# A change to a kernel

A Trainium2 kernel in Tile for eight cores. Each change is traced through the code before it is run; then its result is given, and at the end why.

## The inputs

From the reference program:

~~~python
kernel_name = 'mk_seq_preln_d1_jaxref_r8_8492e7'
~~~

The reference program's inputs, by name, type and shape, before any split over the cores:

~~~text
L0_attn_x: bfloat16 [2, 1024, 128]
L0_attn_h_filter: bfloat16 [4, 128]
L0_attn_g_filter: bfloat16 [4, 128]
L0_attn_h_synth: bfloat16 [4, 128]
L0_attn_g_synth: bfloat16 [4, 128]
L0_attn_norm_gamma: bfloat16 [128]
L0_attn_norm_beta: bfloat16 [128]
L0_ffn_gate_w: bfloat16 [16, 128]
L0_ffn_up_w: bfloat16 [16, 512, 128]
L0_ffn_up_b: bfloat16 [16, 512]
L0_ffn_gw: bfloat16 [16, 512, 128]
L0_ffn_gb: bfloat16 [16, 512]
L0_ffn_down_w: bfloat16 [16, 128, 512]
L0_ffn_down_b: bfloat16 [16, 128]
L0_ffn_sh_gate_w: bfloat16 [256, 128]
L0_ffn_sh_up_w: bfloat16 [256, 128]
L0_ffn_sh_down_w: bfloat16 [128, 256]
~~~

## The kernel

This version passes the check below. Parts that the changes do not touch are left out, as marked.

~~~python
import concourse.bass as bass
from concourse import mybir
F32 = mybir.dt.float32
F16 = mybir.dt.float16
BF16 = mybir.dt.bfloat16
I32 = mybir.dt.int32
ALU = mybir.AluOpType
ACT = mybir.ActivationFunctionType
G8 = [list(range(8))]
LN_EPS = 1e-5
ATT_EPS = 1e-6
CAP = 256
WARM = dict(wa=8, wb=0, wd=1, we=1, wf=2, wg=2, wi=6, wk=4, wl=1, ws0=1, ws1=5, ws2=4, wq=3, wp=3)
NPASS = 3
BIG = 4096
def input_shard_spec():
    e8 = ("core_a", "core_b", "hbm")
    return {
        "L0_attn_x": ("core_a", None, None),
        "L0_ffn_gate_w": (e8, None),
        "L0_ffn_up_w": (e8, None, None),
        "L0_ffn_up_b": (e8, None),
        "L0_ffn_gw": (e8, None, None),
        "L0_ffn_gb": (e8, None),
        "L0_ffn_down_w": (e8, None, None),
        "L0_ffn_down_b": (e8, None),
    }
def kernel(tc, ins, outs):
    nc = tc.nc
    with tc.manual_schedule():
        _body(tc, nc, ins, outs[0])
def _body(tc, nc, ins, out):
    V, S, P, T = nc.vector, nc.scalar, nc.gpsimd, nc.tensor
    x = ins["L0_attn_x"]
    ds = bass.ds
    with (
        tc.sbuf_pool(name="cst", bufs=1) as cp,
        tc.sbuf_pool(name="wrk", bufs=1) as wp,
        tc.psum_pool(name="ps", bufs=1) as pp,
    ):
        def ct(shape, dt, name):
            return cp.tile(shape, dt, name=name)
        def wt(shape, dt, name):
            return wp.tile(shape, dt, name=name)
        def ps1(shape, name, dt=F32):
            return pp.tile(shape, dt, name=name, tag="one", bufs=4)
        x2 = x[0, :, :]
        xt = ct([128, 4, 2, 128], BF16, "xt")
        xh = ct([64, 4, 128], BF16, "xh")
        V.memset(xh[:], 0.0)
        dz = ct([128, 512], BF16, "dz")
        V.memset(dz[:], 0.0)
        def warm(key, full):
            n = full.shape[-1]
            for i in range(WARM.get(key, 0)):
                T.matmul(full, lhsT=dz[:, 0:128], rhs=dz[:, 0:n], start=True, stop=True)
        wat = ps1([128, 512], "wat")
        warm("wa", wat[:])
        nc.sync.dma_start(out=xt[:], in_=x2.rearrange("(q p j) c -> p q j c", q=4, j=2))
        nc.sync.dma_start(out=xh[0:8, 1:4, :], in_=x2[0:768, :].rearrange("(q r) c -> r q c", r=256)[248:256])
# ... lines 61 to 69 left out
        uw = ct([128, 2, 4, 128], BF16, "uw")
        gw = ct([128, 2, 4, 128], BF16, "gw")
        dw = ct([128, 2, 512], BF16, "dw")
        nc.sync.dma_start(out=gw[:], in_=ins["L0_ffn_gw"][:, :, :].rearrange("e (t f) d -> f e t d", f=128))
        nc.sync.dma_start(out=uw[:], in_=ins["L0_ffn_up_w"][:, :, :].rearrange("e (t f) d -> f e t d", f=128))
        nc.sync.dma_start(out=dw[:], in_=ins["L0_ffn_down_w"][:, :, :].rearrange("e d f -> d e f"))
        gwr = ct([2, 128], BF16, "gwr")
        nc.sync.dma_start(out=gwr[:], in_=ins["L0_ffn_gate_w"][:, :])
        gam = ct([128, 128], BF16, "gam")
        bet = ct([128, 128], BF16, "bet")
        nc.sync.dma_start(out=bet[:], in_=ins["L0_attn_norm_beta"][:].partition_broadcast(128))
        nc.sync.dma_start(out=gam[:], in_=ins["L0_attn_norm_gamma"][:].partition_broadcast(128))
        brow = ct([16, 128], BF16, "brow")
        nc.sync.dma_start(out=brow[0:8, :], in_=ins["L0_ffn_gb"][:, :].rearrange("e (t f) -> (e t) f", f=128))
        nc.sync.dma_start(out=brow[8:16, :], in_=ins["L0_ffn_up_b"][:, :].rearrange("e (t f) -> (e t) f", f=128))
        shg = ct([128, 2, 128], BF16, "shg")
        shu = ct([128, 2, 128], BF16, "shu")
# ... lines 87 to 89 left out
        nc.sync.dma_start(out=shd[:], in_=ins["L0_ffn_sh_down_w"][:, :])
        def iota(shape, pattern, name, dt=F32, base=0, cm=0):
            t_ = ct(shape, dt, name)
            P.iota(t_[:], pattern=pattern, base=base, channel_multiplier=cm, allow_small_or_imprecise_dtypes=True)
            return t_
        irow = iota([128, 128], [[1, 128]], "irow")
        pcol = iota([128, 1], [[0, 1]], "pcol", cm=1)
        pi = iota([128, 2], [[0, 2]], "pi", dt=I32, cm=1)
# ... lines 98 to 102 left out
        pid = nc.partition_id()
# ... lines 104 to 106 left out
        idb = ct([128, 128], BF16, "idb")
        V.tensor_scalar(out=idb[:], in0=irow[:], scalar1=pcol[:], scalar2=None, op0=ALU.is_equal)
        V.tensor_scalar(out=idh[:], in0=irow[:], scalar1=pcol[:], scalar2=None, op0=ALU.is_equal)
        pi8 = ct([128, 2], I32, "pi8")
        V.tensor_scalar(out=pi8[:, 0:1], in0=pi[:, 0:1], scalar1=3, scalar2=None, op0=ALU.logical_shift_right)
        V.tensor_scalar(out=pi8[:, 1:2], in0=pi[:, 0:1], scalar1=63, scalar2=None, op0=ALU.bitwise_and)
# ... lines 113 to 130 left out
        mv1 = wt([128, 3, 2], F32, "mv1")
        V.memset(mv1[:], 0.0)
        kvc = wt([128, 10], F32, "kvc")
        V.memset(kvc[:, 9:10], 0.0)
        P.memset(db[:], 0.0)
        nc.sync.dma_start(out=db[0:1, :], in_=ins["L0_ffn_down_b"][:, :].rearrange("e d -> (e d)").unsqueeze(0))
        hTa = ct([128, 8, 256], F16, "hTa")
        hNa = ct([128, 8, 256], F16, "hNa")
        eoa = [ct([128, 8, 128], F16, "eoa%d" % i) for i in range(4)]
        posd = nc.dram_tensor("posd", [8, 4, 128], F16, kind="Internal")
        posd = posd[:, :, :]
        fall = ct([128, 8, 2, 128], BF16, "fall")
        kva = ct([128, 8, 10], F32, "kva")
        xo = xt[:, ds(q, 1), :, :].rearrange("p a j c -> p (a j) c")
        xhq = xh[:, ds(q, 1), :].rearrange("p a c -> p (a c)")
        mkw = ct([128, 136], F32, "mkw")
        P.tensor_copy(mkw[:], msk1[:, ds(q * 128, 136)])
        mk2 = ct([128, 67], F32, "mk2")
        P.tensor_copy(mk2[:], msk3[:, ds(q * 64, 67)])
        st1 = wt([128, 3, 6], F32, "st1")
        for j in range(2):
# ... lines 152 to 156 left out
        V.bn_stats(out=st1[0:64, 2, :], in_=xhq)
        V.bn_aggr(out=mv1[0:64, 2, :], in_=st1[0:64, 2, :])
# ... lines 159 to 163 left out
        D = ct([128, 18, 128], F16, "D")
# ... lines 165 to 175 left out
        P.tensor_scalar(out=D[:, 3, :], in0=idh[:], scalar1=fT[:, 3:4], scalar2=None, op0=ALU.mult)
        V.tensor_scalar(out=xnh[:], in0=xhq, scalar1=mv1[0:64, 2, 0:1], scalar2=rs1[0:64, 2:3], op0=ALU.subtract, op1=ALU.mult)
# ... lines 178 to 186 left out
        DH = [D[:, k, :] for k in range(4)]
        DG = [D[:, 4 + k, :] for k in range(4)]
        DHS = [D[:, 8 + k, :] for k in range(5)]
        DGS = [D[:, 13 + k, :] for k in range(5)]
# ... lines 191 to 197 left out
        V.tensor_tensor(out=fS[:, :, 3:5], in0=f2[:, :, 0:3:2], in1=f2[:, :, 1:4:2], op=ALU.add)
        V.tensor_tensor(out=fS[:, :, 1:2], in0=f2[:, :, 1:2], in1=f2[:, :, 2:3], op=ALU.add)
        V.tensor_copy(fS[:, :, 0:3:2], f2[:, :, 0:4:3])
        l1s = wt([128, 136], F16, "l1s")
        V.tensor_tensor(out=l1s[:], in0=l1p, in1=mkw[:], op=ALU.mult)
# ... lines 203 to 215 left out
        warm("wf", kvf[:])
        def mkD(i, eng):
            if eng is S:
                S.mul(D[:, 8 + i, :], idh[:], fS[:, i // 5, i % 5:i % 5 + 1])
            else:
                V.tensor_scalar(out=D[:, 8 + i, :], in0=idh[:], scalar1=fS[:, i // 5, i % 5:i % 5 + 1], scalar2=None, op0=ALU.mult)
# ... lines 222 to 225 left out
        S.activation(reN[:], ltN, ACT.Relu)
        S.copy(vN[:, 0:128], ltN)
        qN = wt([64, 128], F16, "qN")
        V.scalar_tensor_tensor(out=qN[:], in0=exN[:], scalar=1.0, in1=reN[:], op0=ALU.min, op1=ALU.add)
        bmask = ct([128, 128], F32, "bmask")
        V.tensor_scalar(out=bmask[:], in0=i8[:].rearrange("p a b -> p (a b)"), scalar1=pf8[:, 0:1],
                        scalar2=1.0 / 256, op0=ALU.is_equal, op1=ALU.mult)
        T.matmul(kvp, lhsT=qN[:], rhs=vN[:, 0:129], start=True, stop=True)
        kvb = wt([128, 128], F32, "kvb")
        V.tensor_tensor(out=kvb[:], in0=kvp[:, 0:128], in1=bmask[:], op=ALU.mult)
        S.copy(kvc[:, 8:9], kvp[:, 128:129])
        V.tensor_reduce(out=kvc[:, 0:8], in_=kvb[:].rearrange("p (a b) -> p b a", b=8), axis=mybir.AxisListType.X, op=ALU.add)
        with (
            tc.collective(replica_groups=G8, shared_outs=[kva[:], hTa[:], hNa[:], eoa[0][:], eoa[1][:], eoa[2][:], eoa[3][:], posd, fall[:]], sems=11) as cc,
        ):
            s_kv, s_hT, s_hN, s_pos, s_e0, s_e1, s_e2, s_e3, s_f0, s_f1, s_f2 = cc.sems
            s_eo = (s_e0, s_e1, s_e2, s_e3)
            cc.remote_dma_broadcast_einops(kva[:], kvc[:], remote_sem=s_kv, repeat="R p f -> S p R f")
            xob = wt([128, 2, 128], F32, "xob")
            P.tensor_tensor(out=xob[:], in0=xo, in1=bet[:].unsqueeze(1).broadcast_to([128, 2, 128]), op=ALU.add)
            zx = ct([128, 4, 9], F16, "zx")
            P.memset(zx[:], 0.0)
# ... lines 248 to 254 left out
            itab = ct([128, 256], F16, "itab")
            P.iota(itab[:], pattern=[[1, 256]], base=0, channel_multiplier=0, allow_small_or_imprecise_dtypes=True)
            itab2 = ct([128, 256, 2], F16, "itab2")
            P.iota(itab2[:], pattern=[[1, 256], [0, 2]], base=0, channel_multiplier=0, allow_small_or_imprecise_dtypes=True)
            itab4 = ct([128, 256, 4], F16, "itab4")
            P.iota(itab4[:], pattern=[[1, 256], [0, 4]], base=0, channel_multiplier=0, allow_small_or_imprecise_dtypes=True)
            with tc.psum_pool(name="pw", bufs=1) as pw:
                gps = pw.tile([128, 18], BF16, name="gps", tag="w", bufs=2)
                h1p = ps1([128, 130], "h1p")
                for k in range(4):
                    T.matmul(h1p[:], lhsT=DG[k], rhs=xnT[:, ds(5 + k, 130, 2)], start=(k == 0), stop=(k == 3))
                h2p = ps1([128, 67], "h2p")
                for k in range(4):
                    T.matmul(h2p[:], lhsT=DG[k], rhs=l1s[:, ds(k, 67, 2)], start=(k == 0), stop=(k == 3))
                T.transpose(gps[:, 0:2], gwr[:], idb[0:2, 0:2])
                T.transpose(gps[:, 2:18], brow[:], idb[0:16, 0:16])
                lwf = [ps1([128, 512], "lw%d" % i) for i in range(2)]
                lw = [f_[:, 0:65] for f_ in lwf]
                reT = wt([128, 67], F32, "reT")
                V.tensor_scalar(out=reT[:], in0=ltT[:], scalar1=0.0, scalar2=None, op0=ALU.max)
                exT = wt([128, 67], F32, "exT")
                S.activation(exT[:], ltT[:], ACT.Exp)
                wN = ct([128, 2], F16, "wN")
                V.tensor_copy(wN[:], gps[:, 0:2])
                wsq = wt([128, 2], F16, "wsq")
                V.tensor_tensor(out=wsq[:], in0=wN[:], in1=wN[:], op=ALU.mult)
                nps = ps1([128, 1], "nps")
                for e in range(2):
                    T.matmul(nps[:], lhsT=wsq[:, e:e + 1].broadcast_to([128, 128]), rhs=onesh[:, 0:1], start=(e == 0), stop=(e == 1))
                bnd = wt([128, 1], F32, "bnd")
                warm("wg", lwf[0][:])
                qT = wt([128, 67], F16, "qT")
                V.scalar_tensor_tensor(out=qT[:], in0=exT[:], scalar=1.0, in1=reT[:], op0=ALU.min, op1=ALU.add)
# ... lines 288 to 292 left out
                V.tensor_tensor(out=h1s[:], in0=h1p[:], in1=mkw[:, 2:132], op=ALU.mult)
                gwT = ct([128, 2, 512], BF16, "gwT")
                uwT = ct([128, 2, 512], BF16, "uwT")
                dwT = ct([128, 2, 512], BF16, "dwT")
                shT = ct([128, 512], BF16, "shT")
                shdT = ct([128, 256], BF16, "shdT")
                def wtrans(dst, srcs, name):
                    pt_ = pw.tile([128, 512], BF16, name=name, tag="w", bufs=2)
                    for i, s_ in enumerate(srcs):
                        T.transpose(pt_[:, 128 * i:128 * i + 128], s_, idb[:])
                    S.copy(dst, pt_[:, 0:128 * len(srcs)])
                S.activation(bnd[:], nps[:], ACT.Ln, scale=128 * 1.05, bias=epst[:, 1:2])
                S.activation(bnd[:], bnd[:], ACT.Exp, scale=0.5)
                gsb = ct([128, 18], F32, "gsb")
                V.tensor_copy(gsb[:], gps[:])
                cc.wait_inc(s_kv, 16, acquire=[kva[:]])
                kvs = wt([128, 9], F32, "kvs")
                V.tensor_reduce(out=kvs[:], in_=kva[:, ds(b4 * 4, 4), 0:9].rearrange("p r f -> p f r"), axis=mybir.AxisListType.X, op=ALU.add)
                zm = wt([128, 128], F16, "zm")
                V.tensor_scalar(out=zm[:], in0=bmask[:], scalar1=kvs[:, 8:9], scalar2=None, op0=ALU.mult)
                kvm = wt([128, 128], F16, "kvm")
                V.scalar_tensor_tensor(out=kvm[:].rearrange("p (a b) -> p a b", b=8), in0=bmask[:].rearrange("p (a b) -> p a b", b=8), scalar=256.0,
                                       in1=kvs[:, 0:8].unsqueeze(1).broadcast_to([128, 16, 8]), op0=ALU.mult, op1=ALU.mult)
                lo = [pw.tile([128, 128], F32, name="lo%d" % i, tag="lo%d" % i, bufs=1) for i in range(2)]
                taps1 = (((3, 0), (4, 1)), ((0, 0), (1, 1), (2, 2)))
                for par in range(2):
                    for i, (c, o) in enumerate(taps1[par]):
                        T.matmul(lw[par], lhsT=DGS[c], rhs=h2s[:, o:o + 65], start=(i == 0), stop=False)
                den = ps1([128, 67], "den")
                num = ps1([128, 67], "num")
                T.matmul(den[:], lhsT=zm[:], rhs=qT[:], start=True, stop=True)
# ... lines 324 to 327 left out
                for par in range(2):
                    T.matmul(lo[par][:], lhsT=xnT[:, ds(8 + par, 128, 2)], rhs=idh[:], start=True, stop=False)
                    for c, o in taps0[par]:
                        T.matmul(lo[par][:], lhsT=h1s[:, o:o + 128], rhs=DGS[c], start=False, stop=False)
# ... lines 332 to 335 left out
                S.preload_act_table_set("abs_reciprocal_sqrt_and_small")
                wtrans(shT[:], [shg[:, 0, :], shg[:, 1, :], shu[:, 0, :], shu[:, 1, :]], "shp")
                V.tensor_tensor(out=at[:], in0=num[:], in1=rd[:], op=ALU.mult)
                wtrans(shdT[:], [shd[:, 0:128], shd[:, 128:256]], "shdp")
                W0 = lambda: wtrans(gwT[:, 0, :], [gw[:, 0, t, :] for t in range(4)], "gwp0")
                W1 = lambda: wtrans(uwT[:, 0, :], [uw[:, 0, t, :] for t in range(4)], "uwp0")
                W2 = lambda: wtrans(gwT[:, 1, :], [gw[:, 1, t, :] for t in range(4)], "gwp1")
                l1w = wt([128, 130], F16, "l1w")
                for par in range(2):
                    n_ = len(taps1[par])
                    for i, (c, o) in enumerate(taps1[par]):
                        T.matmul(lw[par], lhsT=DHS[c], rhs=at[:, o:o + 65], start=False, stop=(i == n_ - 1))
                    V.tensor_tensor(out=l1w[:].rearrange("c (i s) -> c s i", s=2)[:, par, :], in0=lw[par],
# ... lines 349 to 361 left out
                h16 = wt([128, 256], F16, "h16")
                hT = wt([128, 256], F16, "hT")
                for j in range(2):
                    V.bn_stats(out=st2[:, j, :], in_=lo[j][:])
# ... lines 366 to 368 left out
                for j in range(2):
                    V.scalar_tensor_tensor(out=ya[:, j, :], in0=lo[j][:], scalar=mv2[:, j, 0:1], in1=gam[:], op0=ALU.subtract, op1=ALU.mult)
                for j in range(2):
                    V.scalar_tensor_tensor(out=x1[:, j, :], in0=ya[:, j, :], scalar=rs2[:, j:j + 1], in1=xob[:, j, :], op0=ALU.mult, op1=ALU.add)
                W0()
                W1()
                sgu = [ps1([128, 512], "sgu%d" % i) for i in range(2)]
                warm("wi", sgu[0][:])
                for j in range(2):
                    V.bn_stats(out=st3[:, j, :], in_=x1[:, j, :])
                for j in range(2):
                    V.bn_aggr(out=mv3[:, j, :], in_=st3[:, j, :])
                    S.activation(rs3[:, j:j + 1], mv3[:, j, 1:2], ACT.Abs_reciprocal_sqrt, bias=epst[:, 0:1])
                hps = [ps1([128, 128], "hps%d" % j, F16) for j in range(2)]
                for j in range(2):
                    V.tensor_scalar(out=h16[:, 128 * j:128 * j + 128], in0=x1[:, j, :], scalar1=mv3[:, j, 0:1], scalar2=rs3[:, j:j + 1],
                                    op0=ALU.subtract, op1=ALU.mult)
                    T.transpose(hps[j][:], h16[:, 128 * j:128 * j + 128], idh[:])
                S.copy(hT[:, 0:128], hps[0][:])
                V.tensor_copy(hT[:, 128:256], hps[1][:])
                S.preload_act_table_set("silu_and_others")
                cc.remote_dma_broadcast_einops(hTa[:], hT[:], remote_sem=s_hT, repeat="R p f -> S p R f")
                cc.remote_dma_broadcast_einops(hNa[:], h16[:], remote_sem=s_hN, repeat="R p f -> S p R f")
                for i in range(2):
                    for t in range(2):
                        T.matmul(sgu[i][:, 256 * t:256 * t + 256], lhsT=shT[:, 256 * i + 128 * t:256 * i + 128 * t + 128], rhs=hT[:], start=True, stop=True)
                ssl = wt([128, 512], F16, "ssl")
                S.activation(ssl[:], sgu[0][:], ACT.Silu)
                W2()
                lgf = ps1([128, 512], "lgn")
                warm("wk", lgf[:])
                wB = ct([128, 128], F16, "wB")
                V.tensor_copy(wB[:].rearrange("p (e k) -> p e k", e=2), wN[:].unsqueeze(2).broadcast_to([128, 2, 64]))
                step = wt([128, NPASS], F32, "step")
                for i in range(NPASS):
                    V.tensor_scalar(out=step[:, i:i + 1], in0=bnd[:], scalar1=2.0 / 64 ** (i + 1), scalar2=None, op0=ALU.mult)
                kst = wt([128, NPASS], F32, "kst")
                V.tensor_scalar(out=kst[:], in0=step[:], scalar1=pf8[:, 1:2], scalar2=None, op0=ALU.mult)
                thr = wt([128, NPASS], F32, "thr")
                V.tensor_tensor(out=thr[:, 0:1], in0=kst[:, 0:1], in1=bnd[:], op=ALU.subtract)
                qn = wt([128, 3], F32, "qn")
                cfin = wt([128, 2], F32, "cfin")
                V.scalar_tensor_tensor(out=cfin[:, 0:1], in0=bnd[:], scalar=-1.0, in1=step[:, 0:1], op0=ALU.mult, op1=ALU.subtract)
                V.tensor_tensor(out=qn[:, 0:1], in0=cfin[:, 0:1], in1=kst[:, 1:2], op=ALU.add)
                V.tensor_tensor(out=cfin[:, 0:1], in0=cfin[:, 0:1], in1=step[:, 1:2], op=ALU.subtract)
                V.tensor_tensor(out=qn[:, 2:3], in0=cfin[:, 0:1], in1=kst[:, 2:3], op=ALU.add)
                V.tensor_tensor(out=cfin[:, 1:2], in0=cfin[:, 0:1], in1=step[:, 2:3], op=ALU.subtract)
                bhalf = ct([128, 128], F16, "bhalf")
                V.tensor_copy(bhalf[:].rearrange("p (e k) -> p e k", e=2), hm[:, :, 0:64])
# ... lines 418 to 431 left out
                ubig_n = ct([128, 128], F16, "ubig_n")
                for dst_, src_ in ((umat_n, umat), (uimat_n, uimat), (ubig_n, ubig)):
                    P.tensor_scalar(out=dst_[:], in0=src_[:], scalar1=-1.0, scalar2=None, op0=ALU.mult)
                slot = ct([128, 2], F32, "slot")
                V.tensor_scalar(out=slot[:, 0:1], in0=pcol[:], scalar1=0.0, scalar2=None, op0=ALU.add)
                V.tensor_scalar(out=slot[:, 1:2], in0=pcol[:], scalar1=128.0, scalar2=None, op0=ALU.add)
                sac = wt([128, 512], F16, "sac")
                V.tensor_tensor(out=sac[:], in0=sgu[1][:], in1=ssl[:], op=ALU.mult)
            with tc.psum_pool(name="pl", bufs=1, reuse_waits="tile") as pl:
                def ps2(shape, name, dt=F32):
                    return pl.tile(shape, dt, name=name, tag="two", bufs=2)
                cc.wait_inc(s_hT, 16, acquire=[hTa[:]])
                lgB = [ps2([128, 1024], "lgB%d" % i) for i in range(2)]
                for c in range(4):
                    T.matmul(lgB[c // 2][:, 512 * (c % 2):512 * (c % 2) + 512], lhsT=wB[:],
                             rhs=hTa[:, 2 * c:2 * c + 2, :].rearrange("p a b -> p (a b)"), start=True, stop=True)
                lgn = lgf[:, 0:32].rearrange("p (a b) -> p a b", b=2)
                warm("wl", lgf[:])
                for r in range(8):
                    for par in range(2):
                        T.matmul(lgn[:, 2 * r + par, :], lhsT=hTa[:, r, 128 * par:128 * par + 128], rhs=wN[:], start=True, stop=True)
                lgs = wt([128, 2, 2, 8], F32, "lgs")
                jkD = wt([128, 1024], F16, "jkD")
                jkA = wt([128, 1024], F16, "jkA")
                cnt = wt([128, 2, NPASS], F32, "cnt")
                flg = wt([128, NPASS], F16, "flg")
                acc = wt([128, 2, 2, 2], F32, "acc")
                lohi = wt([128, 2, 2], F32, "lohi")
                nns, nnes = [], []
                for i in range(NPASS):
                    V.tensor_scalar(out=jkD[:], in0=lgB[0][:], scalar1=thr[:, i:i + 1], scalar2=CAP - 512.0 - 1024.0, op0=ALU.is_lt, op1=ALU.add,
                                    accum_out=cnt[:, 0, i:i + 1])
                    S.activation(jkA[:], lgB[1][:], ACT.Sign, scale=-1.0, bias=thr[:, i:i + 1], accum_out=cnt[:, 1, i:i + 1])
                    pt_ = ps1([128, 512], "wsp%d" % i, BF16)
                    for t in range(4):
                        T.transpose(pt_[:, 128 * t:128 * t + 128], uw[:, 1, t, :] if i == 0 else dw[:, i - 1, 128 * t:128 * t + 128], idb[:])
# ... lines 468 to 488 left out
                    for e in range(2):
                        T.matmul(nne[:, e:e + 1], lhsT=hm[:, e, :], rhs=flg[:, i:i + 1], start=True, stop=True)
                    if i + 1 < NPASS:
                        V.scalar_tensor_tensor(out=thr[:, i + 1:i + 2], in0=nn, scalar=step[:, i:i + 1], in1=qn[:, i:i + 1], op0=ALU.mult, op1=ALU.add)
                    else:
                        V.scalar_tensor_tensor(out=lohi[:], in0=nne.unsqueeze(1).broadcast_to([128, 2, 2]), scalar=step[:, i:i + 1], in1=acc[:, 1],
                                               op0=ALU.mult, op1=ALU.add)
                mk = wt([128, 2, 2, 2, 8], F16, "mk")
                for i in range(2):
                    V.tensor_tensor(out=mk[:, :, i], in0=lgs[:], in1=lohi[:, i, :].unsqueeze(1).unsqueeze(3).broadcast_to([128, 2, 2, 8]), op=ALU.is_ge)
                mkf = mk[:].rearrange("p a h e r -> p a (h e) r")
                V.tensor_tensor(out=zx[:, :, 1:9], in0=mk[:, 0].rearrange("p h e r -> p (h e) r"), in1=mk[:, 1].rearrange("p h e r -> p (h e) r"), op=ALU.add)
                xs = wt([128, 4, 9], F16, "xs")
                V.tensor_tensor_scan(out=xs[:].rearrange("p e k -> p (e k)"), data0=rmask[:].rearrange("p e k -> p (e k)"),
                                     data1=zx[:].rearrange("p e k -> p (e k)"), initial=0.0, op0=ALU.mult, op1=ALU.add)
                ppf = ps1([128, 512], "pps")
                pps = ppf[:, 0:64].rearrange("p (c a r) -> p c a r", c=4, a=2)
                warm("wq", ppf[:])
                both = [pps[:, :, par, :] for par in range(2)]
                tie = [pps[:, 2:4, par, :] for par in range(2)]
                T.matmul(ppf[:, 0:64], lhsT=onesh[:, 0:128], rhs=cbig[:], start=True, stop=False)
                for par in range(2):
                    T.matmul(both[par], lhsT=ubig[:], rhs=mkf[:, par], start=False, stop=False)
# ... lines 512 to 514 left out
                for par in range(2):
                    T.matmul(tie[par], lhsT=ones_n[:], rhs=xs[:, 0:2, 0:8], start=False, stop=False)
                    T.matmul(tie[par], lhsT=onesh[:, 0:128], rhs=xs[:, 0:2, 8:9].broadcast_to([128, 2, 8]), start=False, stop=False)
                    T.matmul(both[par], lhsT=onesh[:, 0:128], rhs=xs[:, :, 0:8], start=False, stop=(par == 1))
                xgf = [ps1([128, 512], "xg0")]
                xg = [xgf[0][:, 0:256]]
                warm("wp", xgf[0][:])
                pose = wt([128, 2, 16], F16, "pose")
                V.tensor_reduce(out=pose[:].rearrange("p e k -> p (e k)"), in_=ppf[:, 0:64].rearrange("p (c k) -> p k c", c=2),
                                axis=mybir.AxisListType.X, op=ALU.min)
                posf = wt([128, 2, 2], F32, "posf")
                S.copy(posf[:], pose[:, :, 14:16])
                cols = [[None] * 16, [None] * 16]
                def pool_cols(e, j0, n):
                    for j in range(j0, j0 + n):
                        pm1 = ct([128, 256], F16, "pm%d_%d" % (e, j))
                        P.tensor_scalar(out=pm1[:], in0=itab[:], scalar1=posf[:, e, j - 14:j - 13], scalar2=None, op0=ALU.is_equal)
                        cols[e][j] = pm1[:]
                pool_cols(0, 14, 2)
                pos16 = wt([128, 32], F16, "pos16")
                S.copy(pos16[:].rearrange("p (r e a) -> p e a r", e=2, a=2), pose[:].rearrange("p e (a r) -> p e a r", a=2))
                ptp = ps1([32, 128], "ptp", F16)
                T.transpose(ptp[:], pos16[:], idh[:])
                posT = wt([32, 128], F16, "posT")
                S.copy(posT[:], ptp[:])
                cc.remote_dma_broadcast_einops(posd, posT[:], remote_sem=s_pos, rearrange="R (S g) p -> S R g p")
                cc.wait_inc(s_pos, 16, acquire=[posd])
                posB = ct([128, 2, 8, 2, 128], F16, "posB")
                for e in range(2):
                    nc.sync.dma_start(out=posB[:, e].rearrange("k r a p -> k r (a p)"),
                                      in_=posd[:, 2 * e:2 * e + 2, :].rearrange("r a p -> r (a p)").unsqueeze(0).broadcast_to([128, 8, 256]))
            with tc.psum_pool(name="pg", bufs=1, reuse_waits="tile") as pg:
                cc.wait_inc(s_hN, 16, acquire=[hNa[:]])
                def onehots(e, j0, n):
                    pm = ct([128, 256, n], F16, "pm%d_%d" % (e, j0))
                    V.tensor_tensor(out=pm[:], in0=(itab2 if n == 2 else itab4)[:], in1=pose[:, e, j0:j0 + n].unsqueeze(1).broadcast_to([128, 256, n]), op=ALU.is_equal)
                    for j in range(n):
                        cols[e][j0 + j] = pm[:, :, j]
                for j0, n in ((0, 2), (2, 4), (6, 4), (10, 2), (12, 2)):
                    onehots(0, j0, n)
                for j0 in (0, 4, 8):
                    onehots(1, j0, 4)
                onehots(1, 12, 2)
                pool_cols(1, 14, 2)
                def gather(e, xg, js):
                    for j in js:
                        par, r = j // 8, j % 8
                        T.matmul(xg, lhsT=hNa[:, r, 128 * par:128 * par + 128], rhs=cols[e][j], start=(j == 0), stop=(j == 15))
                xin = [wt([128, 256], F16, "xin%d" % e) for e in range(2)]
                sc = [wt([128, 2], F32, "sc%d" % e) for e in range(2)]
                eo = [wt([128, 128], F16, "eo%d" % i) for i in range(4)]
                acts = [[], []]
                gu = [[], []]
                def score(e):
                    lsp = ps1([128, 2], "lsp%d" % e)
                    for h in range(2):
                        T.matmul(lsp[:, h:h + 1], lhsT=xin[e][:, 128 * h:128 * h + 128], rhs=wN[:, e:e + 1], start=True, stop=True)
                    S.activation(sc[e][:], lsp[:], ACT.Tanh, scale=0.5)
                    V.tensor_scalar(out=sc[e][:], in0=sc[e][:], scalar1=0.5, scalar2=0.5, op0=ALU.mult, op1=ALU.add)
                def gate_up(e):
                    for t2 in range(2):
                        for wT in (gwT, uwT):
                            g_ = pg.tile([128, 512], F32, name="gu%d%d" % (e, len(gu[e])), tag="g", bufs=4)
                            for i in range(2):
                                t = 2 * t2 + i
                                T.matmul(g_[:, 256 * i:256 * i + 256], lhsT=wT[:, e, 128 * t:128 * t + 128], rhs=xin[e][:], start=True, stop=True)
                            gu[e].append(g_)
                def act(e):
                    for t in range(4):
                        sl = wt([128, 256], F16, "sl%d%d" % (e, t))
                        c = slice(256 * (t % 2), 256 * (t % 2) + 256)
                        S.activation(sl[:], gu[e][2 * (t // 2)][:, c], ACT.Silu, bias=gsb[:, 2 + 4 * e + t:3 + 4 * e + t])
                        ac = wt([128, 256], F16, "ac%d%d" % (e, t))
                        V.scalar_tensor_tensor(out=ac[:], in0=gu[e][2 * (t // 2) + 1][:, c], scalar=gsb[:, 10 + 4 * e + t:11 + 4 * e + t],
                                               in1=sl[:], op0=ALU.add, op1=ALU.mult)
                        acts[e].append(ac)
                def down(e, mid=None):
                    ep = [ps1([128, 128], "ep%d%d" % (e, h)) for h in range(2)]
                    for h in range(2):
# ... lines 594 to 601 left out
                    for i in (2 * e, 2 * e + 1):
                        cc.remote_dma_broadcast_einops(eoa[i][:], eo[i][:], remote_sem=s_eo[i], repeat="R p f -> S p R f")
                pt = ct([128, 2, 2, 8, 2, 128], F16, "pt")
                def tokrows(e, h):
                    V.tensor_scalar(out=pt[:, h, e].rearrange("p a b c -> p (a b c)"), in0=posB[:, e].rearrange("p a b c -> p (a b c)"),
                                    scalar1=slot[:, h:h + 1], scalar2=None, op0=ALU.is_equal)
                gather(0, xg[0], range(16))
                S.copy(xin[0][:], xg[0])
                xg.append(ps1([128, 256], "xg1")[:])
                gather(1, xg[1], range(4))
                score(0)
                gate_up(0)
                act(0)
                gather(1, xg[1], range(4, 16))
                S.copy(xin[1][:], xg[1])
                tokrows(0, 0)
                tokrows(0, 1)
# ... lines 619 to 623 left out
                fo = [wt([128, 128], BF16, "fo%d" % i) for i in range(2)]
                def combine(i, par, rs=range(8)):
                    e, h = i // 2, i % 2
                    for R in rs:
                        T.matmul(fin[par][:], lhsT=pt[:, h, e, R, par, :], rhs=eoa[i][:, R, :], start=False, stop=(i == 3 and R == 7))
                def arrived(i):
                    cc.wait_inc(s_eo[i], 16, acquire=[eoa[i][:]])
                for par in range(2):
                    for t in range(2):
# ... lines 633 to 654 left out
                for h in range(2):
                    cc.remote_dma_broadcast_einops(fall[halves[h], :, 1, :], fo[1][halves[h], :], remote_sem=(s_f1, s_f2)[h], repeat="R p f -> S p R f")
                cc.wait_inc(s_f0, 16, acquire=[fall[:, :, 0, :]])
                for h in range(2):
                    cc.wait_inc((s_f1, s_f2)[h], 16, acquire=[fall[halves[h], :, 1, :]])
                    nc.sync.dma_start(out=outp[halves[h]], in_=fall[halves[h]].rearrange("p r a f -> p r (a f)"))
~~~

## The check

Each version is built for the chip and then run in the instruction-level simulator with its race detector on. The run must end, and the outputs must be finite and agree with the reference within bounds. A version can fail by a data race, a semaphore race, a deadlock, NaN or inf, wrong values, a read of memory that it has not written, or a refusal by the build. The simulator fills memory that was never written with NaN and refuses most reads of bytes that still belong to an earlier tile. Tile gives a tile its slot at its first write; tiles of one tag take their slots in the order in which the code first writes them, while other ready work may be reordered; a deadlock over slots is found when the kernel is built.

## Change 1, to the kernel above

~~~diff
--- before.py
+++ after.py
@@ -10,14 +10,13 @@
 LN_EPS = 1e-5
 ATT_EPS = 1e-6
 CAP = 256
-WARM = dict(wa=8, wb=0, wd=1, we=1, wf=2, wg=2, wi=6, wk=4, wl=1, ws0=1, ws1=5, ws2=4, wq=3, wp=3)
+WARM = dict(wa=8, wb=0, wd=0, we=1, wf=2, wg=2, wi=6, wk=5, wl=1, ws0=1, ws1=5, ws2=4, wq=0, wp=1)
 NPASS = 3
 BIG = 4096
 def input_shard_spec():
     e8 = ("core_a", "core_b", "hbm")
     return {
         "L0_attn_x": ("core_a", None, None),
-        "L0_ffn_gate_w": (e8, None),
         "L0_ffn_up_w": (e8, None, None),
         "L0_ffn_up_b": (e8, None),
         "L0_ffn_gw": (e8, None, None),
@@ -73,7 +72,7 @@
         nc.sync.dma_start(out=gw[:], in_=ins["L0_ffn_gw"][:, :, :].rearrange("e (t f) d -> f e t d", f=128))
         nc.sync.dma_start(out=uw[:], in_=ins["L0_ffn_up_w"][:, :, :].rearrange("e (t f) d -> f e t d", f=128))
         nc.sync.dma_start(out=dw[:], in_=ins["L0_ffn_down_w"][:, :, :].rearrange("e d f -> d e f"))
-        gwr = ct([2, 128], BF16, "gwr")
+        gwr = ct([16, 128], BF16, "gwr")
         nc.sync.dma_start(out=gwr[:], in_=ins["L0_ffn_gate_w"][:, :])
         gam = ct([128, 128], BF16, "gam")
         bet = ct([128, 128], BF16, "bet")
@@ -134,7 +133,9 @@
         V.memset(kvc[:, 9:10], 0.0)
         P.memset(db[:], 0.0)
         nc.sync.dma_start(out=db[0:1, :], in_=ins["L0_ffn_down_b"][:, :].rearrange("e d -> (e d)").unsqueeze(0))
-        hTa = ct([128, 8, 256], F16, "hTa")
+        lgr = ct([128, 8, 256], F16, "lgr")
+        wall = ct([128, 48], F16, "wall")
+        V.memset(wall[:], 0.0)
         hNa = ct([128, 8, 256], F16, "hNa")
         eoa = [ct([128, 8, 128], F16, "eoa%d" % i) for i in range(4)]
         posd = nc.dram_tensor("posd", [8, 4, 128], F16, kind="Internal")
@@ -236,9 +237,9 @@
         S.copy(kvc[:, 8:9], kvp[:, 128:129])
         V.tensor_reduce(out=kvc[:, 0:8], in_=kvb[:].rearrange("p (a b) -> p b a", b=8), axis=mybir.AxisListType.X, op=ALU.add)
         with (
-            tc.collective(replica_groups=G8, shared_outs=[kva[:], hTa[:], hNa[:], eoa[0][:], eoa[1][:], eoa[2][:], eoa[3][:], posd, fall[:]], sems=11) as cc,
+            tc.collective(replica_groups=G8, shared_outs=[kva[:], lgr[0:2], lgr[2:4], hNa[:], eoa[0][:], eoa[1][:], eoa[2][:], eoa[3][:], posd, fall[:]], sems=12) as cc,
         ):
-            s_kv, s_hT, s_hN, s_pos, s_e0, s_e1, s_e2, s_e3, s_f0, s_f1, s_f2 = cc.sems
+            s_kv, s_lh, s_ll, s_hN, s_pos, s_e0, s_e1, s_e2, s_e3, s_f0, s_f1, s_f2 = cc.sems
             s_eo = (s_e0, s_e1, s_e2, s_e3)
             cc.remote_dma_broadcast_einops(kva[:], kvc[:], remote_sem=s_kv, repeat="R p f -> S p R f")
             xob = wt([128, 2, 128], F32, "xob")
@@ -258,16 +259,17 @@
             P.iota(itab2[:], pattern=[[1, 256], [0, 2]], base=0, channel_multiplier=0, allow_small_or_imprecise_dtypes=True)
             itab4 = ct([128, 256, 4], F16, "itab4")
             P.iota(itab4[:], pattern=[[1, 256], [0, 4]], base=0, channel_multiplier=0, allow_small_or_imprecise_dtypes=True)
+            P.memset(lgr[:], 0.0)
             with tc.psum_pool(name="pw", bufs=1) as pw:
-                gps = pw.tile([128, 18], BF16, name="gps", tag="w", bufs=2)
+                gps = pw.tile([128, 32], BF16, name="gps", tag="w", bufs=2)
                 h1p = ps1([128, 130], "h1p")
                 for k in range(4):
                     T.matmul(h1p[:], lhsT=DG[k], rhs=xnT[:, ds(5 + k, 130, 2)], start=(k == 0), stop=(k == 3))
                 h2p = ps1([128, 67], "h2p")
                 for k in range(4):
                     T.matmul(h2p[:], lhsT=DG[k], rhs=l1s[:, ds(k, 67, 2)], start=(k == 0), stop=(k == 3))
-                T.transpose(gps[:, 0:2], gwr[:], idb[0:2, 0:2])
-                T.transpose(gps[:, 2:18], brow[:], idb[0:16, 0:16])
+                T.transpose(gps[:, 0:16], gwr[:], idb[0:16, 0:16])
+                T.transpose(gps[:, 16:32], brow[:], idb[0:16, 0:16])
                 lwf = [ps1([128, 512], "lw%d" % i) for i in range(2)]
                 lw = [f_[:, 0:65] for f_ in lwf]
                 reT = wt([128, 67], F32, "reT")
@@ -275,7 +277,8 @@
                 exT = wt([128, 67], F32, "exT")
                 S.activation(exT[:], ltT[:], ACT.Exp)
                 wN = ct([128, 2], F16, "wN")
-                V.tensor_copy(wN[:], gps[:, 0:2])
+                V.tensor_copy(wN[:], gps[:, ds(pid * 2, 2)])
+                V.tensor_copy(wall[:].rearrange("p (a b) -> p a b", b=16)[:, 0:3:2, :], gps[:, 0:16].unsqueeze(1).broadcast_to([128, 2, 16]))
                 wsq = wt([128, 2], F16, "wsq")
                 V.tensor_tensor(out=wsq[:], in0=wN[:], in1=wN[:], op=ALU.mult)
                 nps = ps1([128, 1], "nps")
@@ -304,7 +307,7 @@
                 S.activation(bnd[:], nps[:], ACT.Ln, scale=128 * 1.05, bias=epst[:, 1:2])
                 S.activation(bnd[:], bnd[:], ACT.Exp, scale=0.5)
                 gsb = ct([128, 18], F32, "gsb")
-                V.tensor_copy(gsb[:], gps[:])
+                V.tensor_copy(gsb[:, 2:18], gps[:, 16:32])
                 cc.wait_inc(s_kv, 16, acquire=[kva[:]])
                 kvs = wt([128, 9], F32, "kvs")
                 V.tensor_reduce(out=kvs[:], in_=kva[:, ds(b4 * 4, 4), 0:9].rearrange("p r f -> p f r"), axis=mybir.AxisListType.X, op=ALU.add)
@@ -339,7 +342,6 @@
                 wtrans(shdT[:], [shd[:, 0:128], shd[:, 128:256]], "shdp")
                 W0 = lambda: wtrans(gwT[:, 0, :], [gw[:, 0, t, :] for t in range(4)], "gwp0")
                 W1 = lambda: wtrans(uwT[:, 0, :], [uw[:, 0, t, :] for t in range(4)], "uwp0")
-                W2 = lambda: wtrans(gwT[:, 1, :], [gw[:, 1, t, :] for t in range(4)], "gwp1")
                 l1w = wt([128, 130], F16, "l1w")
                 for par in range(2):
                     n_ = len(taps1[par])
@@ -372,8 +374,8 @@
                     V.scalar_tensor_tensor(out=x1[:, j, :], in0=ya[:, j, :], scalar=rs2[:, j:j + 1], in1=xob[:, j, :], op0=ALU.mult, op1=ALU.add)
                 W0()
                 W1()
-                sgu = [ps1([128, 512], "sgu%d" % i) for i in range(2)]
-                warm("wi", sgu[0][:])
+                lgf0 = ps1([128, 512], "lgown")
+                warm("wi", lgf0[:])
                 for j in range(2):
                     V.bn_stats(out=st3[:, j, :], in_=x1[:, j, :])
                 for j in range(2):
@@ -386,19 +388,25 @@
                     T.transpose(hps[j][:], h16[:, 128 * j:128 * j + 128], idh[:])
                 S.copy(hT[:, 0:128], hps[0][:])
                 V.tensor_copy(hT[:, 128:256], hps[1][:])
+                lgo = lgf0[0:48, 0:256]
+                T.matmul(lgo, lhsT=wall[:], rhs=hT[:], start=True, stop=True)
+                lhi = wt([48, 256], F16, "lhi")
+                llo = wt([48, 256], F16, "llo")
+                S.copy(lhi[:], lgo)
+                cc.remote_dma_broadcast_einops(lgr[0:2], lhi[0:16], remote_sem=s_lh, rearrange="R (S e) f -> S e R f")
+                V.tensor_tensor(out=llo[32:48], in0=lgo[32:48], in1=lhi[32:48], op=ALU.subtract)
+                cc.remote_dma_broadcast_einops(lgr[2:4], llo[32:48], remote_sem=s_ll, rearrange="R (S e) f -> S e R f")
                 S.preload_act_table_set("silu_and_others")
-                cc.remote_dma_broadcast_einops(hTa[:], hT[:], remote_sem=s_hT, repeat="R p f -> S p R f")
                 cc.remote_dma_broadcast_einops(hNa[:], h16[:], remote_sem=s_hN, repeat="R p f -> S p R f")
-                for i in range(2):
-                    for t in range(2):
-                        T.matmul(sgu[i][:, 256 * t:256 * t + 256], lhsT=shT[:, 256 * i + 128 * t:256 * i + 128 * t + 128], rhs=hT[:], start=True, stop=True)
-                ssl = wt([128, 512], F16, "ssl")
-                S.activation(ssl[:], sgu[0][:], ACT.Silu)
-                W2()
                 lgf = ps1([128, 512], "lgn")
                 warm("wk", lgf[:])
-                wB = ct([128, 128], F16, "wB")
-                V.tensor_copy(wB[:].rearrange("p (e k) -> p e k", e=2), wN[:].unsqueeze(2).broadcast_to([128, 2, 64]))
+                sel = ct([128, 128], F16, "sel")
+                V.tensor_scalar(out=pi8[:, 0:1], in0=pi[:, 0:1], scalar1=1, scalar2=None, op0=ALU.bitwise_and)
+                podd = wt([128, 2], F32, "podd")
+                V.tensor_scalar(out=sel[:], in0=irow[:], scalar1=64.0, scalar2=None, op0=ALU.is_ge)
+                V.tensor_copy(podd[:, 0:1], pi8[:, 0:1])
+                V.tensor_scalar(out=podd[:, 1:2], in0=pcol[:], scalar1=4.0, scalar2=None, op0=ALU.is_lt)
+                V.tensor_scalar(out=sel[:], in0=sel[:], scalar1=podd[:, 0:1], scalar2=podd[:, 1:2], op0=ALU.is_equal, op1=ALU.mult)
                 step = wt([128, NPASS], F32, "step")
                 for i in range(NPASS):
                     V.tensor_scalar(out=step[:, i:i + 1], in0=bnd[:], scalar1=2.0 / 64 ** (i + 1), scalar2=None, op0=ALU.mult)
@@ -435,21 +443,20 @@
                 slot = ct([128, 2], F32, "slot")
                 V.tensor_scalar(out=slot[:, 0:1], in0=pcol[:], scalar1=0.0, scalar2=None, op0=ALU.add)
                 V.tensor_scalar(out=slot[:, 1:2], in0=pcol[:], scalar1=128.0, scalar2=None, op0=ALU.add)
-                sac = wt([128, 512], F16, "sac")
-                V.tensor_tensor(out=sac[:], in0=sgu[1][:], in1=ssl[:], op=ALU.mult)
             with tc.psum_pool(name="pl", bufs=1, reuse_waits="tile") as pl:
                 def ps2(shape, name, dt=F32):
                     return pl.tile(shape, dt, name=name, tag="two", bufs=2)
-                cc.wait_inc(s_hT, 16, acquire=[hTa[:]])
+                cc.wait_inc(s_lh, 16, acquire=[lgr[0:2]])
+                cc.wait_inc(s_ll, 16, acquire=[lgr[2:4]])
                 lgB = [ps2([128, 1024], "lgB%d" % i) for i in range(2)]
                 for c in range(4):
-                    T.matmul(lgB[c // 2][:, 512 * (c % 2):512 * (c % 2) + 512], lhsT=wB[:],
-                             rhs=hTa[:, 2 * c:2 * c + 2, :].rearrange("p a b -> p (a b)"), start=True, stop=True)
+                    T.matmul(lgB[c // 2][:, 512 * (c % 2):512 * (c % 2) + 512], lhsT=sel[:],
+                             rhs=lgr[:, 2 * c:2 * c + 2, :].rearrange("p a b -> p (a b)"), start=True, stop=True)
                 lgn = lgf[:, 0:32].rearrange("p (a b) -> p a b", b=2)
                 warm("wl", lgf[:])
                 for r in range(8):
                     for par in range(2):
-                        T.matmul(lgn[:, 2 * r + par, :], lhsT=hTa[:, r, 128 * par:128 * par + 128], rhs=wN[:], start=True, stop=True)
+                        T.matmul(lgn[:, 2 * r + par, :], lhsT=lgr[:, r, 128 * par:128 * par + 128], rhs=sel[:, 0:128:64], start=True, stop=True)
                 lgs = wt([128, 2, 2, 8], F32, "lgs")
                 jkD = wt([128, 1024], F16, "jkD")
                 jkA = wt([128, 1024], F16, "jkA")
@@ -501,6 +508,14 @@
                 xs = wt([128, 4, 9], F16, "xs")
                 V.tensor_tensor_scan(out=xs[:].rearrange("p e k -> p (e k)"), data0=rmask[:].rearrange("p e k -> p (e k)"),
                                      data1=zx[:].rearrange("p e k -> p (e k)"), initial=0.0, op0=ALU.mult, op1=ALU.add)
+                sgu = [ps1([128, 512], "sgu%d" % i) for i in range(2)]
+                for i in range(2):
+                    for t in range(2):
+                        T.matmul(sgu[i][:, 256 * t:256 * t + 256], lhsT=shT[:, 256 * i + 128 * t:256 * i + 128 * t + 128], rhs=hT[:], start=True, stop=True)
+                ssl = wt([128, 512], F16, "ssl")
+                S.activation(ssl[:], sgu[0][:], ACT.Silu)
+                ssu = wt([128, 512], F16, "ssu")
+                S.copy(ssu[:], sgu[1][:])
                 ppf = ps1([128, 512], "pps")
                 pps = ppf[:, 0:64].rearrange("p (c a r) -> p c a r", c=4, a=2)
                 warm("wq", ppf[:])
@@ -518,6 +533,9 @@
                     T.matmul(both[par], lhsT=onesh[:, 0:128], rhs=xs[:, :, 0:8], start=False, stop=(par == 1))
                 xgf = [ps1([128, 512], "xg0")]
                 xg = [xgf[0][:, 0:256]]
+                gwp1 = ps1([128, 512], "gwp1", BF16)
+                for t in range(4):
+                    T.transpose(gwp1[:, 128 * t:128 * t + 128], gw[:, 1, t, :], idb[:])
                 warm("wp", xgf[0][:])
                 pose = wt([128, 2, 16], F16, "pose")
                 V.tensor_reduce(out=pose[:].rearrange("p e k -> p (e k)"), in_=ppf[:, 0:64].rearrange("p (c k) -> p k c", c=2),
@@ -537,6 +555,7 @@
                 T.transpose(ptp[:], pos16[:], idh[:])
                 posT = wt([32, 128], F16, "posT")
                 S.copy(posT[:], ptp[:])
+                S.copy(gwT[:, 1, :], gwp1[:])
                 cc.remote_dma_broadcast_einops(posd, posT[:], remote_sem=s_pos, rearrange="R (S g) p -> S R g p")
                 cc.wait_inc(s_pos, 16, acquire=[posd])
                 posB = ct([128, 2, 8, 2, 128], F16, "posB")
@@ -550,16 +569,18 @@
                     V.tensor_tensor(out=pm[:], in0=(itab2 if n == 2 else itab4)[:], in1=pose[:, e, j0:j0 + n].unsqueeze(1).broadcast_to([128, 256, n]), op=ALU.is_equal)
                     for j in range(n):
                         cols[e][j0 + j] = pm[:, :, j]
-                for j0, n in ((0, 2), (2, 4), (6, 4), (10, 2), (12, 2)):
-                    onehots(0, j0, n)
+                for j0 in range(0, 14, 2):
+                    onehots(0, j0, 2)
                 for j0 in (0, 4, 8):
                     onehots(1, j0, 4)
                 onehots(1, 12, 2)
                 pool_cols(1, 14, 2)
-                def gather(e, xg, js):
+                sac = wt([128, 512], F16, "sac")
+                P.tensor_tensor(out=sac[:], in0=ssu[:], in1=ssl[:], op=ALU.mult)
+                def gather(e, xg, js, last=15):
                     for j in js:
                         par, r = j // 8, j % 8
-                        T.matmul(xg, lhsT=hNa[:, r, 128 * par:128 * par + 128], rhs=cols[e][j], start=(j == 0), stop=(j == 15))
+                        T.matmul(xg, lhsT=hNa[:, r, 128 * par:128 * par + 128], rhs=cols[e][j], start=(j == 0), stop=(j == last))
                 xin = [wt([128, 256], F16, "xin%d" % e) for e in range(2)]
                 sc = [wt([128, 2], F32, "sc%d" % e) for e in range(2)]
                 eo = [wt([128, 128], F16, "eo%d" % i) for i in range(4)]
@@ -605,7 +626,7 @@
                 def tokrows(e, h):
                     V.tensor_scalar(out=pt[:, h, e].rearrange("p a b c -> p (a b c)"), in0=posB[:, e].rearrange("p a b c -> p (a b c)"),
                                     scalar1=slot[:, h:h + 1], scalar2=None, op0=ALU.is_equal)
-                gather(0, xg[0], range(16))
+                gather(0, xg[0], (*range(10), 14, 10, 11, 15, 12, 13), 13)
                 S.copy(xin[0][:], xg[0])
                 xg.append(ps1([128, 256], "xg1")[:])
                 gather(1, xg[1], range(4))
~~~

### Trace

1. Hunks, in the diff's order.
 - `WARM`: wd 1→0, wk 4→5, wq 3→0, wp 3→1. These are filler matmul counts.
 - `L0_ffn_gate_w` leaves the shard spec, and `gwr` grows to [16,128].
 - `hTa` is replaced by `lgr` [128,8,256]. `wall` [128,48] is new and zeroed on the vector engine.
 - `shared_outs` now lists `lgr[0:2]` and `lgr[2:4]`. There are 12 semaphores: `s_lh` and `s_ll` replace `s_hT`.
 - `P.memset(lgr[:], 0.0)` appears inside the collective.
 - `gps` becomes [128,32]; `wN` is taken at `ds(pid * 2, 2)`; `wall` is filled; `gsb[:, 2:18]` comes from `gps[:, 16:32]`.
 - `W2` is removed. `lgown` replaces the early `sgu`. Local logits `lgo` are split into `lhi` and `llo` and sent. `sel` replaces `wB`.
 - Waits on `s_lh` and `s_ll`; `lgB` and `lgn` are computed from `lgr`.
 - `sgu` and `ssl` move after the scan, where `ssu` is new; `gwp1` and its copy move late; `sac` goes to GpSimd.
 - `onehots(0, ...)` uses pairs; `gather` gets a new order and `last`.

2. Gate weights. Is the slice for the right core? With the spec entry gone, all 16 rows land in `gwr`. The transpose puts row k in column k of `gps`, using the 16×16 identity. `ds(pid * 2, 2)` runs from columns 0:2 on core 0 through 6:8 on core 3 to 14:16 on core 7, always inside the 16. VectorE may read bf16 from PSUM. The bias columns 16:32 land in `gsb[:, 2:18]`, and `act` reads columns 2+4e+t and 10+4e+t, at most 17. Columns 0:2 of `gsb` are no longer written, and no printed line reads them. This closes on `V.tensor_copy(gsb[:, 2:18], gps[:, 16:32])`.

3. `wall`. The view is [128,3,16], and `0:3:2` fills columns 0:16 and 32:48. Columns 16:32 stay zero from `V.memset(wall[:], 0.0)`. `lgo` is therefore 48 rows, with logits in 0:16 and again in 32:48. `S.copy(lhi[:], lgo)` writes all 48 rows, so `lhi[32:48]` exists before the subtract. The subtract has one PSUM and one SBUF input, both at partition 32, and writes 32:48. It is legal, and `llo` is sent only from the written rows.

4. Routing of logits. `"R (S e) f -> S e R f"` splits 16 rows into S=8, e=2. Core 0 gets rows 0:2, core 3 gets 6:8, core 7 gets 14:16, each as [2, R, 256]. Thus `lgr` partitions 0,1 are the high parts of experts 0,1 and partitions 2,3 the low parts. Each wait takes 16 on its own semaphore, the count every other broadcast to eight cores in this kernel waits for.

5. `sel`. The first op gives 1 for columns ≥64. Then `is_equal` against parity and a multiply by p<4 follow. Column 0 selects p=0 and 2; column 64 selects p=1 and 3. So the matmul adds high and low for the right expert, and `sel[:, 0:128:64]` gives the two columns for `lgn`. `pi8[:, 0:1]` is rewritten, but the row masks use the `pf8` copy, and Tile orders the overwrite after printed-order readers. The values are right, provided rows 4:128 of `lgr` are finite, since zero times NaN is NaN. Those rows come from the memset alone.

6. Who orders `P.memset(lgr[:], 0.0)` against the incoming writes? It covers partitions 0:128, so also 0:4, the very bytes named in `shared_outs=[kva[:], lgr[0:2], lgr[2:4], ...]`. It stands after the collective opens, and after `cc.remote_dma_broadcast_einops(kva[:], kvc[:], remote_sem=s_kv, ...)`. By then the buffer has been offered to the peers.

7. Does some chain still make a peer's write later than this memset? Take core A's memset and core B's send of `lhi[0:16]`. B's `lhi` depends on `hT`, hence on `at`, `num`, `kvm`, `kvs`, hence on `cc.wait_inc(s_kv, 16, ...)`. That wait includes A's `kva` broadcast. A traces the broadcast before the memset, and its source is `kvc`, which the memset does not touch. So A's increment carries nothing about the memset. The next sends from A, `lhi`, `llo`, `hNa`, are not awaited by B before B sends its own logits.

8. Do A's local waits help? `wait_inc(s_lh, ..., acquire=[lgr[0:2]])` orders A's matmul after the arrivals. It does not order the arrivals after A's memset. In practice the memset is early and the logits late, but the Trainium skill's architecture page says engines are independent and joined only by semaphores, and unsynchronised access to one memory is a hazard. No semaphore runs from A's GpSimd memset to B's send. The same holds for the `llo` write into `lgr[2:4]`.

9. Contrast with the other new fill: `V.memset(wall[:], 0.0)` is local only. `P.memset(zx[:], 0.0)` is inside the collective but `zx` is not shared. `hNa`, `eoa`, `posd` and `fall` have no printed local write after the collective opens. The `lgr` memset alone writes a shared output after that point.

10. PSUM tag "one", four slots. First writes run `lgown`, `hps0`, `hps1`, `lgn`, the pass tiles, `sgu0`, `sgu1`, `pps`, `gwp1`, `xg0`, `ptp`, `xg1`, `lsp0`. `gwp1` is written before `xg0` because the transposes precede `warm("wp", ...)`. `xg0` can use the slot of `sgu0`, freed by the `ssl` activation; `ptp` that of `sgu1`, freed by `S.copy(ssu[:], sgu[1][:])`; `xg1` that of `pps`; `lsp0` that of `gwp1`, freed by `S.copy(gwT[:, 1, :], gwp1[:])`. Each release stands earlier on its engine than anything waiting for it. No cycle appears. The pass tiles are partly left out.

11. Late moves. `gwT[:, 1, :]` is written before `gate_up(1)`. `sac` on GpSimd reads only the SBUF tiles `ssu` and `ssl`, so its ban on PSUM is kept. `gather(0, ...)` takes 0..9, 14, 10, 11, 15, 12, 13: sixteen distinct blocks, start at 0, stop at 13, which is last. `gather(1, ...)` keeps 15. The pair tiles in `onehots` use `itab2` and distinct names, and fill the same 14 columns. `down` is partly left out but unchanged.

12. Weighing. Arithmetic, routing, slots and operand legality close. What remains is the memset of a shared receive buffer after the collective has opened, with no increment leading from it to any peer's write. That lack of order exists on every schedule. The lesser uncertainty is whether the collective's opening handshake is held back past that memset, which no printed line shows. The forecast is a data race on `lgr[0:4]`.

Verdict before the run: it fails with a data race (chance of passing: 29 in 100).

### Result

The version failed with a data race.

~~~text
concourse.bass_interp.WorkerRaceCondition: Worker process crashed during simulation: 1 (exit code 1), 2 (exit code 1), 3 (exit code 1), 4 (exit code 1), 5 (exit code 1), 6 (exit code 1), 7 (exit code 1), 8 (exit code 1)
Worker 1 raised bass_rust.RaceCondition: Multi-core race on lgr_201: prior op issued by core 0, current op issued by core 5 (detected on core 0)
WRITE(lgr_201) without proper synchronization with prior op WRITE(lgr_201) which is core 0 Pool instruction #34, but this WRITE is only synchronized with core 0 Pool instructions through #23.
Prior Instruction I-318 :  PL Memset out=[dt.float16@lgr_201_set:[[2048, 128], [1, 2048]]] mode=Const constant=0  update:S[Pool_88]+=4 layer=timed_kernel
Current Instruction I-487 :  PL RemoteDMABroadcastHostgenTriggerAnt wait:S[Pool_88]>=29 out=[dt.float16@lgr_201_set:[[2048, 2], [1, 2048]]] in=[dt.float16@lhi_484_set:[[256, 16], [1, 256]]] contiguous_bytes=512 remote_sem=102 remote_sem_name=collective_1_88 local_sem_update=SyncUpdate(sync_type='semaphore', id=127, ant_name='DMAHOSTGEN2_88', update_mode='sem-add-imm', update_value=16, update_reg=None) src_stride_d=524288 src_stride_i=262144 src_stride_j=0 dst_stride_s=512 dst_stride_i=262144 dst_stride_j=0 dim_i=2 dim_j=1 dst_shared=False cce=0 cce_dtype=0 replica_group_size=8 port_peer_only=F [cut]
Prior Instruction Traceback:
File "kernel.py", line 30, in kernel
_body(tc, nc, ins, outs[0])
File "kernel.py", line 262, in _body
P.memset(lgr[:], 0.0)
Current Instruction Traceback:
File "kernel.py", line 30, in kernel
_body(tc, nc, ins, outs[0])
File "kernel.py", line 396, in _body
cc.remote_dma_broadcast_einops(lgr[0:2], lhi[0:16], remote_sem=s_lh, rearran
~~~

## Trying a fix

Steps 6 to 8 found it: core 0's Pool #34, `P.memset(lgr[:], 0.0)`, races core 5's `lhi` send, ordered only through core 0's Pool #23. The repair places the memset before the collective opens, where its ready signal can cover both shared slices.

~~~diff
--- before.py
+++ after.py
@@ -135,4 +135,5 @@
         nc.sync.dma_start(out=db[0:1, :], in_=ins["L0_ffn_down_b"][:, :].rearrange("e d -> (e d)").unsqueeze(0))
         lgr = ct([128, 8, 256], F16, "lgr")
+        P.memset(lgr[:], 0.0)
         wall = ct([128, 48], F16, "wall")
         V.memset(wall[:], 0.0)
@@ -260,5 +261,4 @@
             itab4 = ct([128, 256, 4], F16, "itab4")
             P.iota(itab4[:], pattern=[[1, 256], [0, 4]], base=0, channel_multiplier=0, allow_small_or_imprecise_dtypes=True)
-            P.memset(lgr[:], 0.0)
             with tc.psum_pool(name="pw", bufs=1) as pw:
                 gps = pw.tile([128, 32], BF16, name="gps", tag="w", bufs=2)
~~~

The fill now precedes the `kva` broadcast in GpSimd's order and overlaps both `lgr` slices offered in `shared_outs`, so a peer's send should be ordered after it. Rows 4:128 stay zero. The tile, its size, the semaphores and the counts of 16 do not change. The remaining risk is a fault behind the first: the `llo` send, the late PSUM tiles, or values from the split logits. None shows in the printed lines, so a pass is likely. Chance of passing: 87 in 100.

The patched version passed the check.

The pass confirms that `P.memset(lgr[:], 0.0)` ahead of the collective's opening orders both slices before the peers' pushes under the detector; it was not run on a chip. The patch cures the fault and keeps all of the change, at the price of the fill now standing before `P.tensor_copy(mkw[:], ...)` in GpSimd's order. Which path carries the order, the ready signal or the later `kva` send on the same queue, no run tested alone.

## Why change 1 failed

The rule comes from the message: a local write of bytes that peers push into needs an edge that leads from it to each push, unless it is itself ordered after that push by the wait for its count; a count sent before the write gives no such edge. Before the change nothing printed needed that edge: `hTa` had no printed local write, and its only printed writer was the broadcast itself. The zero fill came in with `lgr`, whose rows 4:128 no peer sends.

On a chip only the checker objects as far as the printed evidence goes: the memset is issued early, the logits arrive a whole attention block later, and no run shows a lost write (not run).

The trace in hindsight. The forecast was right for the right cause. Steps 6 and 7 decided it, and both hold. Step 12's doubt about an opening handshake held back past the memset is settled: the peer was not synchronized with it. Step 8's "The same holds for the `llo` write" is likely but not named by the message. Step 5 leaned on `pf8`, whose definition is left out, and step 10 on pass tiles partly left out; the patched version keeps both, which supports them under this check. The run of the patched version named no second fault.

To carry over. When a change adds a local fill of a buffer listed in `shared_outs`, place the fill before the collective opens, or check that a count sent only after a wait for the fill reaches every peer before its push. A write that is meant to follow the pushes can be ordered by the wait for their count instead, with the written bytes in its `acquire=`.
